# A change to a kernel

A Trainium2 kernel in raw Bass. Each change is traced through the code before it is run; then its result is given, and at the end why.

## The inputs

From the reference program:

~~~python
kernel_name = 'mk_conv_preact_d4_conv_nchw128_r4_27c86f'
~~~

The reference program's inputs, by name, type and shape:

~~~text
x: float32 [2, 32, 64, 64]
L0_conv_mean_table: float32 [16, 16, 32]
L0_conv_std_table: float32 [16, 16, 32]
L0_conv_weight: float32 [1, 32, 1, 1]
L0_conv_bias: float32 [1, 32, 1, 1]
L1_conv_gn_weight: float32 [32]
L1_conv_gn_bias: float32 [32]
L1_conv_w1: float32 [64, 32]
L1_conv_b1: float32 [64]
L1_conv_w2: float32 [32, 64]
L1_conv_b2: float32 [32]
L2_conv_ln_w: float32 [32]
L2_conv_ln_b: float32 [32]
L2_conv_W_in: float32 [128, 32]
L2_conv_conv_w: float32 [64, 4]
L2_conv_conv_b: float32 [64]
L2_conv_W_xproj: float32 [34, 64]
L2_conv_W_dt: float32 [64, 2]
L2_conv_b_dt: float32 [64]
L2_conv_A_log: float32 [64, 16]
L2_conv_D: float32 [64]
L2_conv_W_out: float32 [32, 64]
L3_conv_weight: float32 [32, 288]
L3_conv_offset_w: float32 [18, 32, 3, 3]
L3_conv_mask_w: float32 [9, 32, 3, 3]
~~~

## The kernel

This version passes the check below. Parts that the changes do not touch are left out, as marked.

~~~python
import concourse.bass as bass
import numpy as np
from concourse import mybir
from contextlib import ExitStack
F32 = mybir.dt.float32
BF16 = mybir.dt.bfloat16
U32 = mybir.dt.uint32
ALU = mybir.AluOpType
ACT = mybir.ActivationFunctionType
AX = mybir.AxisListType
P = 128
B, C, H, W = 2, 32, 64, 64
L = H * W
HALF = L // 2
BANK = 512
WP = W + 2
DI = 64
DS = 16
PAIRS = DS // 2
CHUNK = 1024
NCHUNK = L // CHUNK
# ... lines 22 to 25 left out
RING = 3
LAG = 2
PICKS = 4
# ... lines 29 to 35 left out
(V_W0, V_B0, V_GNW, V_GNB, V_B1, V_B2, V_LNW, V_LNB, V_CB, V_BDT, V_D) = range(11)
# ... lines 37 to 44 left out
W_CONV = W_INX + 128
W_INZ = W_CONV + 128
W_BC = W_INZ + 128
# ... lines 48 to 53 left out
NW = W_L3 + 4 * 32
# ... lines 55 to 66 left out
def build(nc, x, mats, vecs, wts, bic, anchors, base, sel, out):
    ctx = ExitStack()
    with ctx:
# ... lines 70 to 76 left out
        wt = sb("wt", [P, NW])
        PS = ctx.enter_context(nc.psum_tensor("PS", [P, 8, BANK], F32))
        def M(k, rows=slice(0, P), cols=slice(0, P)):
            return mat[rows, k, cols]
        def V(k, n=1, rows=slice(0, P)):
            return vec[rows, k:k + n]
# ... lines 83 to 85 left out
        def banks(first, n, rows=slice(0, P)):
            return PS[rows, first:first + n, :].rearrange("p b n -> p (b n)")
# ... lines 88 to 114 left out
        with ExitStack() as stage:
# ... lines 116 to 127 left out
            with nc.Block() as block:
                @block.sync
                def _(sp):
# ... lines 131 to 136 left out
                    sp.dma_start(wt[:, :], wts).then_inc(rest_in, 16)
                    sp.wait_ge(rest_in, 32)
                @block.scalar
                def _(act):
# ... lines 141 to 147 left out
                    nc.scalar.activation(xb[:, :], X[:, :], ACT.Identity, bias=V(V_B0)).then_inc(xb_done, 1)
# ... lines 149 to 174 left out
                def _(v):
# ... lines 176 to 201 left out
                    for n in range(4):
                        cols = slice(n * BANK, (n + 1) * BANK)
# ... lines 204 to 208 left out
        with ExitStack() as stage:
# ... lines 210 to 255 left out
            with nc.Block() as block:
                @block.vector
                def _(v):
# ... lines 259 to 343 left out
                    v.wait_ge(S["exp_done"], 1)
# ... lines 345 to 363 left out
                    for n in range(4):
                        cols = slice(n * BANK, (n + 1) * BANK)
# ... lines 366 to 373 left out
                def _(act):
# ... lines 375 to 378 left out
                    for k, sign in enumerate((1.0, -1.0)):
                        nc.scalar.activation(signs[:, k, :], ident, ACT.Copy, scale=sign).then_inc(S["signs_ready"], 1)
# ... lines 381 to 384 left out
                    for j, dst in enumerate((GD, GU)):
                        act.wait_ge(S["shift_done"], j + 1)
                        nc.scalar.activation(dst[:, :, :].rearrange("p x c -> p (x c)"), banks(0, 5)[:, 0:WP * C],
                                             ACT.Copy).then_inc(S["gd_ready"], 1)
                    act.wait_ge(S["affine_ready"], 1)
                    nc.scalar.activation(G[:, :], G[:, :], ACT.Identity, bias=gn2[:, 5:6], scale=gn2[:, 4:5]).then_inc(S["affine_done"], 1)
                    act.wait_ge(S["sim_ready"], 1)
                    nc.scalar.activation(wk[:, :, :], sim[:, :, :], ACT.Exp).then_inc(S["exp_done"], 1)
                    for m in range(8):
                        act.wait_ge(S["h_psum"], m + 1)
                        nc.scalar.activation(hid[:, m % 2, (m // 2) * BANK:(m // 2 + 1) * BANK], PS[:, 4 + m % 4, :],
                                             ACT.Relu, bias=V(V_B1)).then_inc(S["h_ready"], 1)
                @block.tensor
                def _(pe):
# ... lines 399 to 426 left out
                    nc.tensor.transpose(PS[0:2, 7, 0:2], mmT[:, :], M(M_IDENT, slice(0, 2), slice(0, 2))).then_inc(S["mmB_done"], 1)
                    pe.wait_ge(S["mmB_ready"], 1)
                    nc.tensor.matmul(PS[:, 7, 0:2], M(M_PICKB, slice(0, B)), mmB[:, :], start=True, stop=True).then_inc(S["rng_done"], 1)
# ... lines 430 to 463 left out
                    for n in range(4):
                        pe.wait_ge(S["enh_ready"], n + 1)
                        for r in range(2):
# ... lines 467 to 469 left out
                            nc.tensor.matmul(PS[:, 4 + m % 4, :], wt[:, W_ONE + P * r:W_ONE + P * r + P],
                                             enh[:, n * BANK:(n + 1) * BANK], start=True, stop=True).then_inc(S["h_psum"], 1)
# ... lines 472 to 476 left out
        XN = sb("XN", [P, B, L])
        UZ = sb("UZ", [P, 2 * L])
        u = UZ[:, 0:L]
        zy = UZ[:, L:2 * L]
        wx = sb("wx", [P, P])
        wdt = sb("wdt", [P, P])
        diagD = sb("diagD", [P, P])
        bdt20 = sb("bdt20", [P, 1])
# ... lines 485 to 487 left out
        xn_in = [[sem(f"xn_in{b}{h}") for h in range(2)] for b in range(B)]
        def load_tokens(engine, b, h, shifts):
            q = 2 * b + h
            for j in shifts:
                first = h * HALF + 3 - j
                n = min(HALF, L - first)
                engine.dma_start(XN[32 * j:32 * j + 32, b, first:first + n], g[32 * q:32 * q + 32, 0:n]).then_inc(xn_in[b][h], 16)
        xn_part = [sem(f"xn_part{k}") for k in range(2)]
        def load_part(engine, k, shifts):
            for j in shifts:
                engine.dma_start(XN[32 * j:32 * j + 32, 0, k * CHUNK + 3 - j:(k + 1) * CHUNK + 3 - j],
                                 g[0:32, k * CHUNK:(k + 1) * CHUNK]).then_inc(xn_part[k], 16)
        scratch = sb("scratch", [P, 9 * CHUNK])
# ... lines 501 to 516 left out
        def norm_tensor(pe):
            nc.tensor.matmul(PS[0:DI, 7, 0:P], wt[0:2, W_DTA:W_DTA + DI], wt[0:2, W_DTB:W_DTB + P],
                             start=True, stop=True).then_inc(ln["dt_psum"], 1)
# ... lines 520 to 531 left out
        def norm_scalar(act):
            nc.scalar.activation(negA[:, :], V(V_A, PAIRS), ACT.Exp).then_inc(ln["expA_done"], 1)
# ... lines 534 to 539 left out
            def inverse(n):
                act.wait_ge(ln["var_done"], n + 1)
                nc.scalar.activation(sq_part(n), PS[:, 4 + n, :], ACT.Ln, bias=V(V_EPS)).then_inc(ln["std_done"], 1)
                act.wait_ge(ln["std_done"], n + 1)
                nc.scalar.activation(sq_part(n), sq_part(n), ACT.Exp, scale=-0.5).then_inc(ln["rstd_done"], 1)
# ... lines 545 to 554 left out
        def norm_vector(v):
# ... lines 556 to 562 left out
            for n in range(4):
                cols = slice(n * BANK, (n + 1) * BANK)
                nc.vector.tensor_scalar(g[:, cols], X[:, cols], rstd[:, 0:1], nmrs[:, :], ALU.mult, ALU.add).then_inc(ln["g_ready"], 1)
# ... lines 566 to 572 left out
            v.wait_ge(ln["dt_psum"], 1)
# ... lines 574 to 580 left out
        dl = XN[:, 0, :]
        du = chunk_buffer(0)
        def resid(c):
            return chunk_buffer(2 + c % 2)
# ... lines 585 to 587 left out
        parts = sb("parts", [96, L], BF16)
        prime = sb("prime", [P, 16])
        carry = sb("carry", [P, PAIRS])
        pr = {n: sem("proj_" + n) for n in ("xc_psum", "z_psum", "u_done", "z_done", "dt_psum", "v_ready", "bc_psum",
                                            "hi_done", "r_read", "clamp_done", "exp_done", "log_done", "mid_done", "parts_ready", "delta_ready")}
        sc = {n: sem("scan_" + n) for n in ("b_psum", "c_psum", "b_used", "exp_done", "h_done", "hc_done", "y_done", "y_used",
# ... lines 594 to 613 left out
        log_tmps = [got_flat[:, 0:L], XN[:, 1, :]]
        Bs = [chunk_buffer(1), chunk_buffer(2)]
        dBu = [chunk_buffer(8), got_flat[:, L:L + CHUNK]]
# ... lines 617 to 629 left out
        xn_flat = XN[:, :, :].rearrange("p b n -> p (b n)")
        ramps = [t.rearrange("p (j n) -> p j n", j=SLOPES)
                 for t in (scratch[:, 0:SLOPES * BANK], scratch[:, SLOPES * BANK:2 * SLOPES * BANK], xn_flat[:, 0:SLOPES * BANK])]
        hats = [UZ[:, 6144:6656]] + [xn_flat[:, 4608 + BANK * k:4608 + BANK * (k + 1)] for k in range(RING - 1)]
        picked = [xn_flat[:, 6144 + BANK * k:6144 + BANK * (k + 1)] for k in range(2)]
        loads = [UZ[:, 1024 + 1024 * k:1024 + 1024 * (k + 1)].rearrange("p (r n) -> p r n", r=2) for k in range(RING)]
        pick_rows = [UZ[:, 4096 + BANK * k:4096 + BANK * (k + 1)] for k in range(PICKS)]
# ... lines 637 to 683 left out
        def group_out(act, b, G, g, slot):
            act.wait_ge(l3["o_psum"], G + (SLOTS + 1))
            act.nop(nofuse=True)
            nc.scalar.activation(group_pixels(b, g), group_psum(slot), ACT.Copy).then_inc(l3["o_read"], 1)
# ... lines 688 to 717 left out
        def pair_out(act, m):
            act.wait_ge(l3["o_psum"], GROUPS + 2 * m + 2 + SLOTS)
            nc.scalar.activation(pair_pixels(m), pair_psum(m), ACT.Copy).then_inc(l3["o_read"], 2)
# ... lines 721 to 742 left out
        def project_delta(v, b, c):
            cols = bass.ds(c * CHUNK, CHUNK)
            v.wait_ge(pr["v_ready"], c + (4 * b + 1))
            v.wait_ge(pr["log_done"], c + (4 * b + 1))
            nc.vector.tensor_tensor(dl[:, cols], dl[:, cols], log_tmps[b][:, cols], ALU.add).then_inc(pr["delta_ready"], 1)
        def project_tensor(pe, b, between=nothing):
            if b == 1:
                pe.wait_ge(l3["below_in"], 4)
                pe.wait_ge(l3["below_ready"], 4)
                pe.wait_ge(l3["mask_in"], 1)
            def tokens(n):
                cols = slice(n * BANK, (n + 1) * BANK)
                if b == 0 and n in (0, 2):
                    pe.wait_ge(xn_part[n // 2], 16 * 4)
                elif n % 4 == 0:
                    pe.wait_ge(xn_in[b][n // 4], 16 * 4)
                if n >= 2:
                    pe.wait_ge(pr["z_done"], 8 * b + n - 1)
                nc.tensor.matmul(PS[:, n % 2, :], wx[:, :], XN[:, b, cols], start=True, stop=True).then_inc(pr["xc_psum"], 1)
                nc.tensor.matmul(PS[:, 2 + n % 2, :], wt[:, W_INZ:W_INZ + P], XN[:, b, cols],
                                 start=True, stop=True).then_inc(pr["z_psum"], 1)
            def delta(c):
                pe.wait_ge(pr["u_done"], 8 * b + 2 * c + 2)
                if c:
                    pe.wait_ge(pr["v_ready"], 4 * b + c)
                for n in range(2):
                    last = nc.tensor.matmul(PS[:, 4 + n, :], wdt[:, :], u[:, (2 * c + n) * BANK:(2 * c + n + 1) * BANK],
                                            start=True, stop=True)
                last.then_inc(pr["dt_psum"], 1)
            def b_and_c(c):
                if c == 0:
                    pe.wait_ge(pr["z_done"], 8 * b + 8)
                if c >= 2:
                    pe.wait_ge(pr["r_read"], 4 * b + c - 1)
                for n in range(2):
                    last = nc.tensor.matmul(PS[0:96, 2 * (c % 2) + n, :], wt[:, W_BC:W_BC + 96],
                                            u[:, (2 * c + n) * BANK:(2 * c + n + 1) * BANK], start=True, stop=True)
                last.then_inc(pr["bc_psum"], 1)
            for n in range(4):
                tokens(n)
            delta(0)
            between(0)
            tokens(4), tokens(5), delta(1), tokens(6), tokens(7), delta(2)
            b_and_c(0), b_and_c(1)
            delta(3)
            between(1)
            b_and_c(2)
# ... lines 790 to 795 stand in the diff
                cols = slice(n * BANK, (n + 1) * BANK)
                act.wait_ge(pr["xc_psum"], k + 1)
                nc.scalar.activation(u[:, cols], PS[:, n % 2, :], ACT.Silu, bias=V(V_CB)).then_inc(pr["u_done"], 1)
                act.wait_ge(pr["z_psum"], k + 1)
                nc.scalar.activation(zy[:, cols], PS[:, 2 + n % 2, :], ACT.Silu).then_inc(pr["z_done"], 1)
            def high(c):
                act.wait_ge(pr["bc_psum"], 4 * b + c + 1)
                nc.scalar.activation(parts[:, c * CHUNK:(c + 1) * CHUNK], banks(2 * (c % 2), 2, slice(0, 96)),
                                     ACT.Copy).then_inc(pr["hi_done"], 1)
            def middle(c):
                act.wait_ge(pr["r_read"], 4 * b + c + 1)
                nc.scalar.activation(parts[0:DI, c * CHUNK:(c + 1) * CHUNK], resid(c)[0:DI, :], ACT.Copy).then_inc(pr["mid_done"], 1)
            def exp(c):
                act.wait_ge(pr["clamp_done"], 4 * b + c + 1)
                cols = slice(c * CHUNK, (c + 1) * CHUNK)
                nc.scalar.activation(log_tmps[b][:, cols], log_tmps[b][:, cols], ACT.Exp).then_inc(pr["exp_done"], 1)
            def log(c):
                act.wait_ge(pr["exp_done"], 4 * b + c + 1)
                cols = slice(c * CHUNK, (c + 1) * CHUNK)
                nc.scalar.activation(log_tmps[b][:, cols], log_tmps[b][:, cols], ACT.Ln, bias=1.0).then_inc(pr["log_done"], 1)
            for n in range(4):
                gated(n)
            between(0)
            for n in range(4, 8):
                gated(n)
            nc.scalar.preload_act_table_set("natural_log_exp_and_others")
            exp(0), exp(1), high(0), exp(2), high(1)
            between(1)
            middle(0), high(2), exp(3), middle(1), log(0)
            between(2)
            high(3), middle(2), log(1), log(2), middle(3), log(3)
            between(3)
        def project_vector(v, b, between=nothing):
            def preactivation(c):
                cols = slice(c * CHUNK, (c + 1) * CHUNK)
                v.wait_ge(pr["dt_psum"], 4 * b + c + 1)
                if b == 1 and c == 0:
                    v.wait_ge(l3["table_in"], 32)
                nc.vector.tensor_scalar(log_tmps[b][:, cols], banks(4, 2), V(V_BDT), 20.0, ALU.add, ALU.min).then_inc(pr["clamp_done"], 1)
                nc.vector.tensor_scalar(dl[:, cols], banks(4, 2), bdt20[:, :], 0.0, ALU.add, ALU.max).then_inc(pr["v_ready"], 1)
            def left(c):
                v.wait_ge(pr["hi_done"], 4 * b + c + 1)
                if c >= 2:
                    v.wait_ge(pr["mid_done"], 4 * b + c - 1)
                    v.wait_ge(pr["parts_ready"], 4 * b + c - 1)
                nc.vector.tensor_tensor(resid(c)[0:DI, :], banks(2 * (c % 2), 2, slice(0, DI)),
                                        parts[0:DI, c * CHUNK:(c + 1) * CHUNK], ALU.subtract).then_inc(pr["r_read"], 1)
            def low(c):
                rows = parts[0:32, c * CHUNK:(c + 1) * CHUNK]
                v.wait_ge(pr["mid_done"], 4 * b + c + 1)
                nc.vector.tensor_tensor(rows, resid(c)[0:32, :], rows, ALU.subtract).then_inc(pr["parts_ready"], 1)
            preactivation(0)
            between(0)
            preactivation(1), preactivation(2), left(0), preactivation(3), left(1)
            between(1)
            low(0), left(2), low(1)
            between(2)
            if b == 0:
                project_delta(v, 0, 0)
                left(3), low(2)
                helped_du(v, 0)
                low(3)
            else:
                left(3), low(2), low(3)
            between(3)
        def broadcast(pe, i, j, which, first, waited):
            i, j = i + j // PAIRS, j % PAIRS
            if waited:
                pe.wait_ge(*waited)
            for n in range(2):
                last = nc.tensor.matmul(PS[:, first + n, :], selb[:, which, j, :],
                                        parts[:, bass.ds(i * CHUNK + n * BANK, BANK)], start=True, stop=True)
            last.then_inc(sc["c_psum" if which else "b_psum"], 1)
        def start_y(pe, i, c):
            pe.wait_ge(sc["y_used"], c + 1)
            for n in range(2):
                nc.tensor.matmul(PS[:, 4 + n, :], diagD[:, :], u[:, bass.ds(i * CHUNK + n * BANK, BANK)],
                                 start=True, stop=False)
        def add_states(pe, c, j):
            pe.wait_ge(sc["hc_done"], c * PAIRS + (j + 2))
            for n in range(2):
                last = nc.tensor.matmul(PS[:, 4 + n, :], wt[:, W_SUM:W_SUM + P], dBC[:, j % 2, n * BANK:(n + 1) * BANK],
                                        start=False, stop=(j == PAIRS - 1))
            last.then_inc(sc["y_done"], 1)
        def scan_tensor(pe, i, c, between=nothing, ends=False):
            for j in range(PAIRS):
# ... lines 882 to 884 left out
                broadcast(pe, i, j, 1, 2, (sc["hc_done"], s + 1))
# ... lines 886 to 889 left out
                if not ends or j + 1 < PAIRS:
                    broadcast(pe, i, j + 1, 0, 0, (sc["h_done"], s + 3))
            add_states(pe, c, PAIRS - 1)
        def scan_scalar(act, i, c, between=nothing):
            act.wait_ge(pr["delta_ready"], c + 1)
            for j in range(PAIRS):
# ... lines 896 to 898 left out
                nc.scalar.activation(dA[:, j % 2, :], dl[:, bass.ds(i * CHUNK, CHUNK)], ACT.Exp,
                                     scale=negA[:, j:j + 1]).then_inc(sc["exp_done"], 1)
                if j in TURN_AFTER:
                    between(TURN_AFTER.index(j))
        def gate(v, tok, c):
            v.wait_ge(sc["y_done"], c * PAIRS + (PAIRS + 2))
            nc.vector.tensor_tensor(zy[:, tok], banks(4, 2), zy[:, tok], ALU.mult).then_inc(sc["y_used"], 1)
        def scan_vector(v, i, c, between=nothing):
            tok = bass.ds(i * CHUNK, CHUNK)
            v.wait_ge(pr["v_ready"], c + 1)
            v.wait_ge(pr["log_done"], c + 1)
            tell(v, nc.vector.tensor_tensor(dl[:, tok], dl[:, tok], log_tmps[1][:, tok], ALU.add), pr["delta_ready"], c + 1)
            vchain(v, nc.vector.tensor_tensor(du, dl[:, tok], u[:, tok], ALU.mult))
            for j in range(PAIRS):
                s = c * PAIRS + j
                v.wait_ge(sc["b_psum"], s + 1)
                tell(v, nc.vector.tensor_tensor(banks(0, 2), du, banks(0, 2), ALU.mult), sc["b_used"], s + 2)
                v.wait_ge(sc["exp_done"], s + 1)
                v.wait_ge(sc["hc_done"], s + 1)
                tell(v, nc.vector.tensor_tensor_scan(hs, dA[:, j % 2, :], banks(0, 2), carry[:, j:j + 1], ALU.mult, ALU.add),
                     sc["h_done"], s + 3)
                nc.vector.tensor_copy(carry[:, j:j + 1], hs[:, CHUNK - 1:CHUNK])
                v.wait_ge(sc["c_psum"], s + 1)
                v.wait_ge(sc["y_done"], s + 1)
                nc.vector.tensor_tensor(dBC[:, j % 2, :], hs, banks(2, 2), ALU.mult).then_inc(sc["hc_done"], 1)
# ... lines 924 to 926 left out
        LAST = NCHUNK * PAIRS
        def helped_tensor(pe, c):
            for j in range(PAIRS):
                s = c * PAIRS + j
                if s + 1 < LAST:
                    broadcast(pe, c, j + 1, 1, 2, (sc["hc_done"], s + 2))
                if s + 3 < LAST:
                    broadcast(pe, c, j + 3, 0, 0, (sc["b_used"], s + 4))
                if j == 0:
                    start_y(pe, c, c)
                add_states(pe, c, j)
                if c == NCHUNK - 1 and j in (5, 6):
                    output_first(pe, j - 5)
        def copy_b(act, s):
            act.wait_ge(sc["dbu_done"], s + 1)
            act.wait_ge(sc["b_psum"], s + 1)
            nc.scalar.activation(Bs[s % 2], banks(0, 2), ACT.Copy).then_inc(sc["b_used"], 1)
        def helped_scalar(act, c):
            act.wait_ge(pr["delta_ready"], c + 1)
            for j in range(PAIRS):
                s = c * PAIRS + j
# ... lines 948 to 953 stand in the diff
            pool.wait_ge(sc["du_done"], c + 1)
            for j in range(PAIRS):
                s = c * PAIRS + j
                pool.wait_ge(sc["b_used"], s + 2)
                pool.wait_ge(sc["h_done"], s + 1)
                nc.gpsimd.tensor_tensor(dBu[j % 2], dus[c % 2], Bs[j % 2], ALU.mult).then_inc(sc["dbu_done"], 1)
                if c + 1 < NCHUNK:
                    cols = slice((c + 1) * CHUNK, (c + 2) * CHUNK)
                    if j == 2:
                        pool.wait_ge(pr["v_ready"], c + 2)
                        pool.wait_ge(pr["log_done"], c + 2)
                        nc.gpsimd.tensor_tensor(dl[:, cols], dl[:, cols], log_tmps[0][:, cols], ALU.add).then_inc(pr["delta_ready"], 1)
                    if j == 4:
                        pool.wait_ge(pr["delta_ready"], c + 2)
                        nc.gpsimd.tensor_tensor(dus[(c + 1) % 2], dl[:, cols], u[:, cols], ALU.mult).then_inc(sc["du_done"], 1)
        def helped_du(v, c):
            v.wait_ge(pr["delta_ready"], c + 1)
            if c >= 2:
                v.wait_ge(sc["dbu_done"], (c - 1) * PAIRS + 2)
            nc.vector.tensor_tensor(dus[c % 2], dl[:, c * CHUNK:(c + 1) * CHUNK], u[:, c * CHUNK:(c + 1) * CHUNK],
                                    ALU.mult).then_inc(sc["du_done"], 1)
        def helped_vector(v, c):
            for j in range(PAIRS):
                s = c * PAIRS + j
                v.wait_ge(sc["dbu_done"], s + 3)
                v.wait_ge(sc["exp_done"], s + 1)
                v.wait_ge(sc["hc_done"], s + 1)
                tell(v, nc.vector.tensor_tensor_scan(hs, banks(6, 2), dBu[j % 2], carry[:, j:j + 1], ALU.mult, ALU.add),
                     sc["h_done"], s + 3)
                nc.vector.tensor_copy(carry[:, j:j + 1], hs[:, CHUNK - 1:CHUNK])
                if j == 0 and c:
                    gate(v, slice((c - 1) * CHUNK, c * CHUNK), c - 1)
                v.wait_ge(sc["c_psum"], s + 1)
                v.wait_ge(sc["y_done"], s + 1)
                nc.vector.tensor_tensor(dBC[:, j % 2, :], hs, banks(2, 2), ALU.mult).then_inc(sc["hc_done"], 1)
            if c == NCHUNK - 1:
                output_vector(v, 0, (0, 1))
                gate(v, slice(c * CHUNK, (c + 1) * CHUNK), c)
        def output_half(pe, b, h, n):
            q = 2 * b + h
            last = nc.tensor.matmul(PS[32 * q:32 * q + 32, n, :], wt[:, W_OUT:W_OUT + C],
                                    zy[:, h * HALF + n * BANK:h * HALF + (n + 1) * BANK], start=True, stop=True)
            if h == 1:
                last.then_inc(sc["o_psum"], 1)
        def output_first(pe, n):
            pe.wait_ge(sc["b_used"], LAST + 1)
            pe.wait_ge(sc["y_used"], NCHUNK)
            for h in range(2):
                output_half(pe, 0, h, n)
        def output_tensor(pe, b):
# ... lines 1004 to 1006 left out
            for n in range(2 - 2 * b, 4):
                if n == 2:
                    pe.wait_ge(sc["y_used"], NCHUNK * (b + 1) + 1)
                output_half(pe, b, 1, n)
        def output_vector(v, b, banks_of):
            rows = slice(64 * b, 64 * b + 64)
            for n in banks_of:
                cols = slice(n * BANK, (n + 1) * BANK)
                v.wait_ge(sc["o_psum"], 4 * b + n + 1)
                vchain(v, nc.vector.tensor_tensor(X[rows, cols], X[rows, cols], PS[rows, n, :], ALU.add))
                gn_bank_stats(v, n, rows)
        def prepare(b):
            rows = slice(64 * b, 64 * b + 64)
# ... lines 1020 to 1026 left out
            om = scratch[:, 8 * CHUNK:9 * CHUNK].rearrange("p (g k) -> p g k", k=32)
# ... lines 1028 to 1051 left out
            def tensor(pe, between=nothing):
# ... lines 1053 to 1060 left out
                for n in range(2):
                    for q in range(4):
                        for dy in range(3):
                            first = q * QUARTER + n * BANK + dy * W
                            last = nc.tensor.matmul(PS[32 * q:32 * q + 32, 4 + n, :], wt[0:96, W_OFF + 32 * dy:W_OFF + 32 * dy + 32],
                                                    G3[:, first:first + BANK], start=(dy == 0), stop=(dy == 2))
# ... lines 1067 to 1069 left out
            def scalar(act, between=nothing):
# ... lines 1071 to 1075 left out
                for n in range(4):
                    act.wait_ge(l3["shift_done"], 4 * b + n + 1)
                    nc.scalar.activation(tab[rows, 16 * n:16 * n + 16, 2, :], PS[rows, n, :].rearrange("p (x c) -> p x c", c=C),
                                         ACT.Copy).then_inc(l3["below_in"], 1)
# ... lines 1080 to 1082 left out
                nc.scalar.activation(msk, msk, ACT.Exp, scale=-1.0).then_inc(l3["mask_exp"], 1)
                between(2)
            def vector(v, between=nothing):
# ... lines 1086 to 1096 left out
                for n in range(4):
                    xs = slice(16 * n, 16 * n + 16)
# ... lines 1099 to 1111 left out
                cols = G3.rearrange("p (y x) -> p y x", x=W)
                v.wait_ge(l3["g3_in"], 96 * (b + 1))
                vchain(v, nc.vector.memset(cols[0:32, :, 0], 0.0))
                tell(v, nc.vector.memset(cols[64:96, :, W - 1], 0.0), l3["g3_ready"], b + 1)
                between(0)
                v.wait_ge(l3["base_in"], 16 * (b + 1))
                gs = slice(b * GROUPS, (b + 1) * GROUPS)
                def positions(half):
                    part = slice(16 * half, 16 * half + 16)
                    v.wait_ge(l3["off_psum"], 2 * b + half + 1)
                    vchain(v, nc.vector.transpose(om[:, part, :].rearrange("p g k -> p (g k)"), PS[:, 4 + half, :]))
                    vchain(v, nc.vector.tensor_tensor(yx[:, part, :], om[:, part, 0:18], bases[:, part, :], ALU.add))
                def corners(half):
                    part = slice(16 * half, 16 * half + 16)
                    vchain(v, nc.vector.tensor_scalar(corner0[:, part, :], yx[:, part, :], 0.5, 0.0, ALU.subtract, ALU.max))
                    vchain(v, nc.vector.tensor_scalar(corner0[:, part, :], corner0[:, part, :], float(H - 2), ROUND, ALU.min, ALU.add))
                    vchain(v, nc.vector.tensor_scalar(corner0[:, part, :], corner0[:, part, :], ROUND, None, ALU.subtract))
                    vchain(v, nc.vector.scalar_tensor_tensor(
                        idx_all[:, b * n_idx:(b + 1) * n_idx].rearrange("p (g k) -> p g k", k=TAPS)[:, part, :],
                        corner0[:, part, 0::2], float(W), corner0[:, part, 1::2], ALU.mult, ALU.add))
# ... lines 1132 to 1155 left out
        def dense_fields(v):
# ... lines 1157 to 1164 left out
            vchain(v, nc.vector.tensor_scalar(blk, x, 0.0625, 0.5, ALU.mult, ALU.subtract))
            vchain(v, nc.vector.tensor_scalar(blk, blk, 0.0, 3.0, ALU.max, ALU.min))
            vchain(v, nc.vector.tensor_scalar(blk, blk, ROUND, None, ALU.add))
            vchain(v, nc.vector.tensor_scalar(blk, blk, ROUND, None, ALU.subtract))
# ... lines 1169 to 1173 left out
        def dense_table(v):
            at = tabs[1][64:P, :, 0, :].rearrange("p (b j s) c -> p s j b c", b=4, s=2)
            up = slice(64, P)
            nc.vector.tensor_tensor(steps_odd[up, :, :, :], at[:, 1], at[:, 0], ALU.subtract).then_inc(de["steps_out"], 1)
            v.wait_ge(de["rows_out"], 1)
            nc.vector.tensor_copy(steps[up, 0, :, :], at[:, 0, 0])
            nc.vector.tensor_tensor(steps[up, 1:8, :, :], at[:, 0, 1:8], at[:, 1, 0:7], ALU.subtract)
            nc.vector.tensor_tensor(steps[up, 8, 0:3, :], at[:, 0, 0, 1:4], at[:, 1, 7, 0:3], ALU.subtract)
# ... lines 1182 to 1192 left out
        def dense_load(sp, n):
            half, q, d = BATCHES[n]
            k, cols = n % RING, slice(half * BANK, (half + 1) * BANK)
            if n >= RING:
                sp.wait_ge(de["ramps"], (SLOPES + 2) * (n - RING + 1))
            sp.dma_start(loads[k][:, :, :], rows_dram[q, 6 * d:6 * d + 2, cols].partition_broadcast(P)).then_inc(load[k], 16)
        def dense_load_pick(sp, n):
            half, q, d = BATCHES[n]
            k, cols = n % PICKS, slice(half * BANK, (half + 1) * BANK)
            if n >= PICKS:
                sp.wait_ge(de["t_used"], n - PICKS + 1)
            for i in range(4):
                sp.dma_start(pick_rows[k][32 * i:32 * i + 32, :], rows_dram[q, 6 * d + 2 + i, cols].partition_broadcast(32)
                             ).then_inc(load_pick[k][0], 16)
        def dense_scalar(act, n):
            k, up = n % RING, slice(64, P)
# ... lines 1209 to 1211 left out
            elif n == 1:
# ... lines 1213 to 1217 left out
            nc.scalar.activation(hats[k], loads[k][:, 0, :], ACT.Abs, bias=negy[:, 0:1]).then_inc(de["ramps"], 1)
            nc.scalar.activation(ramps[k][:, 0, :], loads[k][:, 1, :], ACT.Relu, bias=knot[:, 0:1]).then_inc(de["ramps"], 1)
            act.wait_ge(de["ramps"], (SLOPES + 2) * n + 1)
            nc.scalar.activation(hats[k], hats[k], ACT.Relu, bias=1.0, scale=-1.0).then_inc(de["ramps"], 1)
            for j in range(1, SLOPES):
                rows = up if j == SLOPES - 1 else slice(0, P)
                nc.scalar.activation(ramps[k][rows, j, :], loads[k][rows, 1, :], ACT.Relu, bias=knot[rows, j:j + 1]).then_inc(de["ramps"], 1)
        def dense_weights(v, n):
            k, up = n % RING, slice(64, P)
            for j in range(SLOPES):
                rows = up if j == SLOPES - 1 else slice(0, P)
# ... lines 1229 to 1231 left out
        def dense_sample(pe, n):
            k, up = n % RING, slice(64, P)
# ... lines 1234 to 1239 left out
            for j in range(SLOPES):
                rows = up if j == SLOPES - 1 else slice(0, P)
# ... lines 1242 to 1257 left out
        def dense_add(v, half):
            cols = slice(half * BANK, (half + 1) * BANK)
# ... lines 1260 to 1263 left out
            nc.vector.tensor_tensor(resids[1][:, cols], resids[1][:, cols], PS[:, 4 + half, :], ALU.add).then_inc(de["added"], 1)
# ... lines 1265 to 1275 left out
        IN_PREPARE = IN_SCAN + NCHUNK * TURNS
# ... lines 1277 to 1279 left out
        with nc.Block() as block:
            @block.sync
            def _(sp):
# ... lines 1283 to 1288 left out
                for q in range(4):
                    own = slice(32 * q, 32 * q + 32)
# ... lines 1291 to 1311 left out
            def _(pool):
                nc.gpsimd.memset(w3[:, :, :], 0.0).then_inc(l3["w3_zero"], 1)
                pool.wait_ge(l3["w3_zero"], 1)
                for s, rows in enumerate((slice(64, P), slice(0, 64))):
# ... lines 1316 to 1321 left out
                for c in range(NCHUNK):
# ... lines 1323 to 1325 left out
                    pool.wait_ge(l3["table_in"], 32 * (b + 1))
                    pool.wait_ge(l3["idx_ready"], 2 * b + 1)
                    for G in range(first, first + SLOTS):
                        group_gather(pool, b, G, G % SLOTS, idx_all[:, G * TAPS:(G + 1) * TAPS])
                    turns = GROUPS // SLOTS - 1
                    with nc.gpsimd.Fori(0, turns) as i:
                        for k in range(SLOTS):
                            slot = (first + k) % SLOTS
                            group_gather(pool, b, i * SLOTS + (first + SLOTS + k), slot, idx_slot[:, slot, :])
                    for G in range(first + SLOTS * (turns + 1), first + GROUPS):
                        group_gather(pool, b, G, G % SLOTS, idx_slot[:, G % SLOTS, :])
            @block.tensor
            def _(pe):
# ... lines 1339 to 1351 stand in the diff
                prep[0][1](pe)
                project_tensor(pe, 1, lambda k: tensor_turn(pe, k))
                pe.wait_ge(pr["parts_ready"], 8)
                broadcast(pe, 0, 0, 0, 0, (sc["b_used"], NCHUNK * PAIRS + 1))
                with nc.tensor.Fori(0, NCHUNK - 1) as i:
                    scan_tensor(pe, i, i + NCHUNK, lambda k: tensor_turn_in_loop(
                        pe, 0, i * TURNS + (IN_SCAN + k), i * TURNS + (IN_SCAN + k), IN_SCAN + k))
                scan_tensor(pe, NCHUNK - 1, 2 * NCHUNK - 1, lambda k: tensor_turn(pe, IN_PREPARE - TURNS + k), ends=True)
                output_tensor(pe, 1)
                prep[1][1](pe, lambda k: tensor_turn(pe, IN_PREPARE + k))
                for G in range(IN_PREPARE + 3, B * GROUPS + 1):
                    if G <= GROUPS:
                        tensor_turn(pe, G)
                    elif G % 2 == 0:
                        m = (G - GROUPS) // 2 - 1
                        if m == 0:
                            pe.wait_ge(l3["resid_in"], 64 * B)
                        if m == GROUPS // 4:
                            pe.wait_ge(de["added"], 1)
                        pair_multiply(pe, m)
                    for n in batches_after(G):
                        dense_sample(pe, n)
                        if n >= LAG:
                            dense_sum(pe, n - LAG)
                    if G == LAST_TURN:
                        for n in range(len(BATCHES) - LAG, len(BATCHES)):
                            dense_sum(pe, n)
# ... lines 1379 to 1386 stand in the diff
                project_scalar(act, 1, lambda k: scalar_turn(act, k))
                with nc.scalar.Fori(0, NCHUNK) as i:
                    scan_scalar(act, i, i + NCHUNK, lambda k: scalar_turn_in_loop(
                        act, 0, i * TURNS + (IN_SCAN + k), i * TURNS + (IN_SCAN + k), IN_SCAN + k))
                prep[1][2](act, lambda k: scalar_turn(act, IN_PREPARE + k))
                for G in range(IN_PREPARE + 3, B * GROUPS + 1):
                    if G <= GROUPS:
                        scalar_turn(act, G)
                    elif G % 2 == 0:
                        pair_out(act, (G - GROUPS) // 2 - 1)
                    for n in batches_after(G):
                        for k in range(0 if n == 0 else n + 2, min(n + 3, len(BATCHES))):
                            dense_scalar(act, k)
            @block.vector
            def _(v):
                norm_vector(v)
                nc.vector.memset(idx_all[:, GROUPS * TAPS:], 0)
                for k, (signal, n) in enumerate((
                        (sc["h_done"], 2), (sc["hc_done"], 1), (sc["y_done"], 2), (sc["y_used"], 1), (sc["b_used"], 1),
                        (sc["dbu_done"], 2),
# ... lines 1407 to 1413 stand in the diff
                output_vector(v, 0, (2, 3))
                for k in range(2):
                    v.wait_ge(xn_part[k], 16 * 4)
                for b, h in ((0, 1), (1, 0), (1, 1)):
                    v.wait_ge(xn_in[b][h], 16 * 4)
                prep[0][3](v)
                project_vector(v, 1, lambda k: vector_turn(v, k))
                vchain(v, nc.vector.memset(carry[:, :], 0.0))
                v.wait_ge(pr["parts_ready"], 8)
                with nc.vector.Fori(0, NCHUNK) as i:
                    vchain.enter(i, 1)
                    def turn(k):
                        G = i * TURNS + (IN_SCAN + k)
                        group_weigh(v, G, (IN_SCAN + k) % SLOTS, (i + (IN_SCAN + k) // SLOTS) * (16 * TAPS) + 16 * TAPS)
                    scan_vector(v, i, i + NCHUNK, turn)
                vchain.leave(NCHUNK)
# ... lines 1430 to 1483 left out
def _bicubic_rows():
    wy = _bicubic_weights(3 * H, 4)[H // 2:H // 2 + H]
    wx = _bicubic_weights(3 * W, 4)[W // 2:W // 2 + W]
    k = (wy.T[:, None, :, None] * wx.T[None, :, None, :]).reshape(16, L)
    replaced = (5 + 1 - 4) * 4 + (6 + 1 - 5)
    rows = np.zeros((64, HALF), np.float32)
    for h in range(2):
        part = k[:, h * HALF:(h + 1) * HALF]
        rows[h] = part[replaced]
        rows[32 + 16 * h:48 + 16 * h] = part
# ... lines 1494 to 1504 left out
def _selectors():
    s = np.zeros((96, 2, PAIRS, 2, DI), np.float32)
    for part in range(3):
        for j in range(PAIRS):
            for h in range(2):
                s[32 * part + 2 * j + h, 0, j, h] = 1.0
                s[32 * part + 16 + 2 * j + h, 1, j, h] = 1.0
    return s.reshape(96, 2 * PAIRS * P)
def kernel(**inputs):
# ... lines 1514 to 1518 left out
    for col, v in ((V_W0, rep(a["L0_conv_weight"], 4)), (V_B0, rep(a["L0_conv_bias"], 4)),
# ... lines 1520 to 1522 left out
                   (V_CB, rep(a["L2_conv_conv_b"], 2)), (V_BDT, rep(a["L2_conv_b_dt"], 2)),
                   (V_D, rep(a["L2_conv_D"], 2))):
        vecs[:, col] = v
    vecs[:, V_A:V_A + PAIRS] = a["L2_conv_A_log"].reshape(DI, PAIRS, 2).transpose(2, 0, 1).reshape(P, PAIRS)
# ... lines 1527 to 1536 left out
    for j in range(4):
        for d in range(2):
            w[32 * j:32 * j + 32, W_INX + 64 * d:W_INX + 64 * d + 64] = a["L2_conv_W_in"][:DI].T
            w[32 * j:32 * j + 32, W_CONV + 64 * d:W_CONV + 64 * d + 64] = a["L2_conv_conv_w"][:, j]
    for d in range(2):
        w[96:128, W_INZ + 64 * d:W_INZ + 64 * d + 64] = a["L2_conv_W_in"][DI:].T
    for part in range(3):
        w[0:64, W_BC + 32 * part:W_BC + 32 * part + 32] = a["L2_conv_W_xproj"][2:].T
    w[0:2, W_DTA:W_DTA + 64] = a["L2_conv_W_xproj"][0:2]
    for d in range(2):
        w[0:2, W_DTB + 64 * d:W_DTB + 64 * d + 64] = a["L2_conv_W_dt"].T
        for m in range(2):
            w[64 * d:64 * d + 64, W_SUM + 64 * m:W_SUM + 64 * m + 64] = np.eye(DI)
# ... lines 1550 to 1569 left out
~~~

## The check

Each version is built for the chip and then run in the instruction-level simulator with its race detector on. The run must end, and the outputs must be finite and agree with the reference within bounds. A version can fail by a data race, a semaphore race, a deadlock, NaN or inf, wrong values, a read of memory that it has not written, or a refusal by the build. The simulator fills memory that was never written with NaN and refuses most reads of bytes that still belong to an earlier tile.

## Change 1, to the kernel above

~~~diff
--- before.py
+++ after.py
@@ -790,6 +790,108 @@
             between(2)
             b_and_c(3)
             between(3)
+        def softplus_exp(act, c):
+            cols = slice(c * CHUNK, (c + 1) * CHUNK)
+            act.wait_ge(pr["clamp_done"], c + 1)
+            nc.scalar.activation(log_tmps[0][:, cols], log_tmps[0][:, cols], ACT.Exp).then_inc(pr["exp_done"], 1)
+        def softplus_log(act, c):
+            cols = slice(c * CHUNK, (c + 1) * CHUNK)
+            act.wait_ge(pr["exp_done"], c + 1)
+            nc.scalar.activation(log_tmps[0][:, cols], log_tmps[0][:, cols], ACT.Ln, bias=1.0).then_inc(pr["log_done"], 1)
+        def project_first_tensor(pe):
+            def u_bank(n):
+                if n in (0, 2):
+                    pe.wait_ge(xn_part[n // 2], 16 * 4)
+                elif n == 4:
+                    pe.wait_ge(xn_in[0][1], 16 * 4)
+                if n >= 2:
+                    pe.wait_ge(pr["u_done"], n - 1)
+                nc.tensor.matmul(PS[:, n % 2, :], wx[:, :], XN[:, 0, n * BANK:(n + 1) * BANK],
+                                 start=True, stop=True).then_inc(pr["xc_psum"], 1)
+            def z_bank(n):
+                if n >= 2:
+                    pe.wait_ge(pr["z_done"], n - 1)
+                nc.tensor.matmul(PS[:, 6 + n % 2, :], wt[:, W_INZ:W_INZ + P], XN[:, 0, n * BANK:(n + 1) * BANK],
+                                 start=True, stop=True).then_inc(pr["z_psum"], 1)
+            def delta(c):
+                pe.wait_ge(pr["u_done"], 2 * c + 2)
+                if c:
+                    pe.wait_ge(pr["v_ready"], c)
+                for n in range(2):
+                    last = nc.tensor.matmul(PS[:, 4 + n, :], wdt[:, :], u[:, (2 * c + n) * BANK:(2 * c + n + 1) * BANK],
+                                            start=True, stop=True)
+                last.then_inc(pr["dt_psum"], 1)
+            def b_and_c(c):
+                if c:
+                    pe.wait_ge(pr["r_read"], c)
+                for n in range(2):
+                    last = nc.tensor.matmul(PS[0:96, 2 + n, :], wt[:, W_BC:W_BC + 96],
+                                            u[:, (2 * c + n) * BANK:(2 * c + n + 1) * BANK], start=True, stop=True)
+                last.then_inc(pr["bc_psum"], 1)
+            for c in range(NCHUNK):
+                u_bank(2 * c), u_bank(2 * c + 1)
+                if c:
+                    b_and_c(c - 1)
+                if c == NCHUNK - 1:
+                    pe.wait_ge(pr["parts_ready"], 1)
+                    broadcast(pe, 0, 0, 0, 0, (pr["u_done"], 8))
+                z_bank(2 * c), z_bank(2 * c + 1)
+                if c == NCHUNK - 1:
+                    b_and_c(c)
+                delta(c)
+            pe.wait_ge(pr["parts_ready"], 3)
+            broadcast(pe, 0, 1, 0, 0, (sc["b_used"], 2))
+            broadcast(pe, 0, 0, 1, 2, (pr["r_read"], 4))
+            broadcast(pe, 0, 2, 0, 0, (sc["b_used"], 3))
+            pe.wait_ge(pr["parts_ready"], 4)
+        def project_first_scalar(act):
+            def silu_u(n):
+                act.wait_ge(pr["xc_psum"], n + 1)
+                nc.scalar.activation(u[:, n * BANK:(n + 1) * BANK], PS[:, n % 2, :], ACT.Silu, bias=V(V_CB)).then_inc(pr["u_done"], 1)
+            def silu_z(n):
+                act.wait_ge(pr["z_psum"], n + 1)
+                nc.scalar.activation(zy[:, n * BANK:(n + 1) * BANK], PS[:, 6 + n % 2, :], ACT.Silu).then_inc(pr["z_done"], 1)
+            def high(c):
+                act.wait_ge(pr["bc_psum"], c + 1)
+                nc.scalar.activation(parts[:, c * CHUNK:(c + 1) * CHUNK], banks(2, 2, slice(0, 96)), ACT.Copy).then_inc(pr["hi_done"], 1)
+            def middle(c):
+                act.wait_ge(pr["r_read"], c + 1)
+                nc.scalar.activation(parts[0:DI, c * CHUNK:(c + 1) * CHUNK], resid(c)[0:DI, :], ACT.Copy).then_inc(pr["mid_done"], 1)
+            for c in range(NCHUNK):
+                silu_u(2 * c), silu_u(2 * c + 1)
+                if c:
+                    high(c - 1)
+                silu_z(2 * c), silu_z(2 * c + 1)
+                if 0 < c < NCHUNK - 1:
+                    middle(c - 1)
+            nc.scalar.preload_act_table_set("natural_log_exp_and_others")
+            softplus_exp(act, 0), softplus_log(act, 0)
+            middle(2)
+            copy_b(act, 0)
+            high(3)
+            softplus_exp(act, 1), softplus_log(act, 1)
+            middle(3)
+        def project_first_vector(v):
+            def preactivation(c):
+                cols = slice(c * CHUNK, (c + 1) * CHUNK)
+                v.wait_ge(pr["dt_psum"], c + 1)
+                nc.vector.tensor_scalar(log_tmps[0][:, cols], banks(4, 2), V(V_BDT), 20.0, ALU.add, ALU.min).then_inc(pr["clamp_done"], 1)
+                nc.vector.tensor_scalar(dl[:, cols], banks(4, 2), bdt20[:, :], 0.0, ALU.add, ALU.max).then_inc(pr["v_ready"], 1)
+            def left(c):
+                v.wait_ge(pr["hi_done"], c + 1)
+                if c >= 2:
+                    v.wait_ge(pr["mid_done"], c - 1)
+                    v.wait_ge(pr["parts_ready"], c - 1)
+                nc.vector.tensor_tensor(resid(c)[0:DI, :], banks(2, 2, slice(0, DI)), parts[0:DI, c * CHUNK:(c + 1) * CHUNK],
+                                        ALU.subtract).then_inc(pr["r_read"], 1)
+            def low(c):
+                part = parts[0:32, c * CHUNK:(c + 1) * CHUNK]
+                v.wait_ge(pr["mid_done"], c + 1)
+                nc.vector.tensor_tensor(part, resid(c)[0:32, :], part, ALU.subtract).then_inc(pr["parts_ready"], 1)
+            preactivation(0), left(0), preactivation(1), low(0), left(1), preactivation(2), low(1), left(2)
+            project_delta(v, 0, 0)
+            helped_du(v, 0)
+            left(3), low(2), preactivation(3), low(3)
         def project_scalar(act, b, between=nothing):
             def gated(n):
                 k = 8 * b + n
@@ -948,6 +1050,10 @@
                 act.wait_ge(sc["h_done"], s + 2)
                 nc.scalar.activation(banks(6, 2), dl[:, c * CHUNK:(c + 1) * CHUNK], ACT.Exp,
                                      scale=negA[:, j:j + 1]).then_inc(sc["exp_done"], 1)
+                if c < 2 and j == 4:
+                    softplus_exp(act, c + 2)
+                if c < 2 and j == 5:
+                    softplus_log(act, c + 2)
                 if s + 1 < LAST:
                     copy_b(act, s + 1)
         def helped_gpsimd(pool, c):
@@ -1339,13 +1445,7 @@
                 norm_tensor(pe)
                 pe.wait_ge(ln["rstd_done"], 4)
                 pe.wait_ge(ln["normed"], 4)
-                project_tensor(pe, 0)
-                pe.wait_ge(pr["parts_ready"], 1)
-                broadcast(pe, 0, 0, 0, 0, (pr["r_read"], 3))
-                pe.wait_ge(pr["parts_ready"], 4)
-                broadcast(pe, 0, 1, 0, 0, (sc["b_used"], 2))
-                broadcast(pe, 0, 0, 1, 2, None)
-                broadcast(pe, 0, 2, 0, 0, (sc["b_used"], 3))
+                project_first_tensor(pe)
                 for c in range(NCHUNK):
                     helped_tensor(pe, c)
                 output_tensor(pe, 0)
@@ -1379,8 +1479,7 @@
             @block.scalar
             def _(act):
                 norm_scalar(act)
-                project_scalar(act, 0)
-                copy_b(act, 0)
+                project_first_scalar(act)
                 for c in range(NCHUNK):
                     helped_scalar(act, c)
                 prep[0][2](act)
@@ -1407,7 +1506,7 @@
                         (l3["prod_done"], SLOTS), (l3["o_psum"], SLOTS), (l3["o_read"], 2))):
                     nc.vector.memset(prime[:, k:k + 1], 0.0).then_inc(signal, n)
                 vchain(v, nc.vector.memset(carry[:, :], 0.0))
-                project_vector(v, 0)
+                project_first_vector(v)
                 v.wait_ge(pr["parts_ready"], 4)
                 for c in range(NCHUNK):
                     helped_vector(v, c)
~~~

### Trace

1. Hunks in order.
 - New helpers `softplus_exp`/`softplus_log` work in place on `log_tmps[0]`, with `clamp_done`, `exp_done`, `log_done`.
 - `project_first_tensor`: xc in banks 0-1, z moved to banks 6-7, delta in banks 4-5, B/C always in banks 2-3, and the first four broadcasts.
 - `project_first_scalar`: silus, `high`, `middle`, softplus 0 and 1, and an early `copy_b(act, 0)`.
 - `project_first_vector`: `preactivation`, `left`, `low`, `project_delta`, `helped_du`, reordered.
 - `helped_scalar`: softplus for chunk c+2 at j = 4 and 5.
 - The tensor, scalar and vector blocks call the new functions in place of the batch 0 ones.

2. Banks 0-1. `u_bank(n)` waits `u_done >= n - 1`. For n = 2 that is 1, the silu of bank 0; for n = 7 it is 6, the silu of u_bank(5), same bank. The B broadcast then waits `u_done` 8, so both last readers are done. The second broadcast waits `b_used` 2 (prime 1 plus `copy_b(0)`), the third waits 3 (`copy_b(1)`).

3. Banks 6-7. `z_bank(n)` waits `z_done >= n - 1`, the same pairing. Who held them before? Variance banks `PS[:, 4 + n, :]` are read by Ln before `rstd_done`, and the tensor block waits `rstd_done` 4. Bank 7 also holds the `dt_psum` product, read by the vector engine in lines left out. Does `z_bank(1)` write over it unread? `wdt` has to be complete before `delta(0)`, which itself waits only on `u_done`; the retained `ln["normed"]` 4 is the printed wait that can cover those weights. The increments are unprinted, so no fault rests there. Later writers of 6-7 are the scalar exps, behind the `z_psum` waits for TensorE's writes and, for the last `silu_z` reads, behind ScalarE's own wait for `exp_done` 1 in `softplus_log`.

4. Banks 4-5. `delta(c)` waits `v_ready >= c`, meaning both reads of `preactivation(c-1)`, the second carrying the increment. `start_y` for c = 0 meets only the primed `y_used` 1. Can it overwrite `preactivation(3)`'s input? The function ends with `pe.wait_ge(pr["parts_ready"], 4)`; `low(3)` follows `preactivation(3)` on VectorE, whose queue the Trainium skill's PSUM page calls strict FIFO. Ordered.

5. Banks 2-3. `b_and_c(c)` waits `r_read >= c`; `left(c-1)` had itself waited `hi_done` c, so ScalarE and VectorE readers are both finished. The C broadcast waits `r_read` 4. Reads of `u`: `b_and_c(0)` follows u_bank(3)'s wait for 2, `b_and_c(1)` follows 4, `b_and_c(2)` follows 6, `b_and_c(3)` follows 8. Each equals the silu count needed.

6. `dl` is `XN[:, 0, :]`, and `preactivation(c)` overwrites it. For c = 0 it writes columns 0:1024 after `dt_psum` 1; `delta(0)` stands after u and z banks 0 and 1. Matmuls complete in program order, so XN columns 0:1024 are read. For c = 3, `z_bank(6), z_bank(7)` precede `delta(3)`. Incoming loads: part 0 reaches column 1026, part 1 starts at 1024, half 1 at 2048; each is waited for before its first use. `preactivation(0)` no longer follows `xn_part[1]`, but touches none of part 1's destination. The loads' source `g` is read by batch 1's loads too, which the old projection did not wait for either; the vector waits for those only before `prep[0][3]`.

7. Early buffers. `resid(2)` is `chunk_buffer(2)`, which is also `Bs[1]`. Could `copy_b(1)` overwrite it before `low(2)` reads? It waits `b_psum` 2; that broadcast comes after `pe.wait_ge(pr["parts_ready"], 3)`, and 3 is `low(2)`. `middle(2)` is earlier on ScalarE, and `low(2)` waited `mid_done` 3 before giving that increment, so its read is behind the same wait. `Bs[0]` is chunk 1, apart from residual chunks 2 and 3. `helped_du` now precedes `low(2)`; would `dus[0]` alias chunk 2? Its definition is left out, but it is read while `Bs[1]` is live, so chunk 2 is not available to it; and chunk 3 already held `resid(3)` across it before. `left(3)` waits `mid_done` 2 and `parts_ready` 2, freeing `resid(1)`.

8. `parts`. The first broadcast reads all 96 rows of chunk 0 after `parts_ready` 1. `low(0)` waited `mid_done` 1, after `r_read` 1, after `hi_done` 1. The other chunks are read only after `parts_ready` 4.

9. Deadlock walk.
 - PE trip c = 1: `b_and_c(0)`, then `delta(1)` on `u_done` 4 and `v_ready` 1.
 - `left(0)` gives `r_read` 1; ScalarE's `middle(0)` follows; `low(0)` and `left(1)` proceed.
 - Trip c = 3: `b_and_c(2)` needs `r_read` 2, `parts_ready` 1 is available, `u_done` 8 comes before `high(2)`. `left(2)` gives `r_read` 3, then `b_and_c(3)` and `delta(3)` on `v_ready` 3.
 - ScalarE tail: exp 0, log 0, `middle(2)` (`r_read` 3), `copy_b(0)` on primed `dbu_done` and `b_psum` 1, `high(3)` (`bc_psum` 4), exp 1, log 1, `middle(3)` (`r_read` 4).
 - VectorE: `project_delta` needs only `log_done` 1, `left(3)` needs `hi_done` 4, `low(2)` needs `mid_done` 3, `preactivation(3)` needs `dt_psum` 4, `low(3)` needs `mid_done` 4.
 - PE's `b_used` 3 needs `copy_b(1)`, reached through `delta_ready` 1 and primed `h_done` 2. No cycle.

10. Late softplus. GpSimd at c = 0, 1, 2, j = 2 needs `log_done` 2, 3, 4. Log 1 is in the projection, log 2 at c = 0 j = 5, log 3 at c = 1 j = 5. All are produced without depending on their consumer. `clamp_done` 3 and 4 exist before the helped vector loop. `exp_done` and `log_done` both end at 4, what batch 1's `4 * b` counts expect; the other pr counts end at 8 or 4 as before.

11. Removed wait: `z_done` 8 on PE. Who orders `gate`'s access to `zy`? VectorE waited `hi_done` 4, and `high(3)` stands after the last `silu_z` on strict-FIFO ScalarE. The removed `r_read` 3 is replaced by `u_done` 8, since B/C no longer uses banks 0-1.

12. Tables and names. Silu ends before the preload; Copy, Exp and Ln follow, and the named set holds Exp and Ln. `copy_b`, `broadcast` and `helped_du` are closures resolved at call time. No allocation is added; operands keep earlier forms, and GpSimd gains no PSUM operand.

13. Weighing. No printed line yields a fault. The riskiest accesses are `z_bank(1)` on bank 7, resting on `normed` 4, and `copy_b(1)` over `resid(2)`, closed by the `parts_ready` 3 wait. The forecast is a pass.

Verdict before the run: it passes the check (chance of passing: 87 in 100).

### Result

The version passed the check. It also gave the right result on a Trainium2 chip.

## Why change 1 passed

A near version failed with a data race:

~~~text
RaceCondition: Single-core race (core 0)
WRITE(scratch) without proper synchronization with prior op READ(scratch) which is DVE instruction #209, but this WRITE is only synchronized with DVE instructions through #208.
Prior Instruction I-4356 : DVE TensorTensor wait:S[proj_mid_done]>=3 out=[dt.bfloat16@parts_set+2048:[[4096, 32], [1, 1024]]] in=[dt.float32@scratch_set+2048:[[9216, 32], [1, 1024]], dt.bfloat16@parts_set+2048:[[4096, 32], [1, 1024]]] op=AluOpType.subtract  update:S[proj_parts_ready]++1
[cut]
~~~

From that version to this one:

~~~diff
--- before.py
+++ after.py
@@ -840,4 +840,5 @@
                     b_and_c(c)
                 delta(c)
+            pe.wait_ge(pr["parts_ready"], 3)
             broadcast(pe, 0, 1, 0, 0, (sc["b_used"], 2))
             broadcast(pe, 0, 0, 1, 2, (pr["r_read"], 4))
~~~

The easiest place to break was the double use of one scratch chunk. `resid(2)` is `chunk_buffer(2)`, and `Bs = [chunk_buffer(1), chunk_buffer(2)]` makes it `Bs[1]` as well. `low(2)` on VectorE reads `resid(c)[0:32, :]`. `copy_b(act, 1)` on ScalarE writes `Bs[1]` after waiting `dbu_done` 2, which priming meets, and `b_psum` 2. So `b_psum` 2 must imply that `low(2)` has finished. It does because TensorE runs `pe.wait_ge(pr["parts_ready"], 3)` before `broadcast(pe, 0, 1, 0, 0, (sc["b_used"], 2))`, and the third `parts_ready` increment belongs to `low(2)`.

The near version lacks exactly that wait. Its message names the prior reader: I-4356, a subtract waiting `proj_mid_done` >= 3, reading 32 partitions by 1024 columns of `scratch` and updating `proj_parts_ready`. That is `low(2)`. The writer is cut from the message; it is likely `copy_b(1)`, the write that the missing wait guards. It was ordered with VectorE only through instruction #208, one short of the reader #209.

The rule comes from the message and the code: a write over bytes that another engine reads needs a semaphore chain from that read or from a later compute instruction of the reading engine, unless a drain with a signal, or a draining barrier, orders the two. The old code had `pe.wait_ge(pr["parts_ready"], 4)` before the same broadcast.

The trace in hindsight. The forecast was right. Step 7 decided it: it asked whether `copy_b(1)` could overwrite `resid(2)` before `low(2)` reads, and closed it with the `parts_ready` 3 wait.

The counts in steps 2, 4, 5 and 9 recount correctly.

Step 3 rested on unprinted `normed` increments, and step 7 inferred where `dus[0]` lies from its other uses. The pass settles both for the simulator's race detector. The chip run shows a right result, not the absence of every race.

To carry over. When a projection is reordered so that a scan's first buffer copy can start earlier, check each scratch chunk that serves both phases. The semaphore that releases the copy must follow the other engine's last read of that chunk.
